# A change to a kernel

A Trainium2 kernel in raw Bass. Each change is traced through the code before it is run; then its result is given, and at the end why.

## The inputs

From the reference program:

~~~python
kernel_name = 'mk_seq_postln_d2_jaxref_r4_ca66f6'
~~~

The reference program's inputs, by name, type and shape:

~~~text
L0_attn_x: float32 [8, 1024, 256]
L0_attn_Wq: float32 [256, 256]
L0_attn_bq: float32 [256]
L0_attn_Wk: float32 [256, 256]
L0_attn_bk: float32 [256]
L0_attn_Wv: float32 [256, 256]
L0_attn_bv: float32 [256]
L0_attn_Wo: float32 [256, 256]
L0_attn_bo: float32 [256]
L0_ffn_controller: float32 [256, 16, 4]
L0_ffn_f1: float32 [256, 16, 4, 64]
L0_ffn_f2: float32 [16, 4, 64, 256]
L0_ffn_bias: float32 [16, 4, 64]
L1_attn_Wqkv: float32 [768, 256]
L1_attn_Wproj: float32 [256, 256]
L1_attn_bproj: float32 [256]
L1_ffn_router_prob: float32 [4, 512, 4]
L1_ffn_norm_w: float32 [256]
L1_ffn_norm_b: float32 [256]
L1_ffn_q_w: float32 [256, 256]
L1_ffn_q_b: float32 [256]
L1_ffn_k_w: float32 [256, 256]
L1_ffn_k_b: float32 [256]
L1_ffn_v_w: float32 [256, 256]
L1_ffn_v_b: float32 [256]
L1_ffn_o_w: float32 [256, 256]
L1_ffn_o_b: float32 [256]
~~~

## The kernel

This version passes the check below. Parts that the changes do not touch are left out, as marked.

~~~python
import itertools
from contextlib import ExitStack
import concourse.bass as bass
from concourse import mybir
f32 = mybir.dt.float32
f32r = mybir.dt.float32r
bf16 = mybir.dt.bfloat16
ACT = mybir.ActivationFunctionType
ALU = mybir.AluOpType
AX = mybir.AxisListType.X
P = 128
NSEQ, T, D = 8, 1024, 256
# ... lines 13 to 36 left out
def alone(eng):
    eng.nop(nofuse=True)
def wait_alone(eng, sem, value):
    eng.wait_ge(sem, value)
    alone(eng)
# ... lines 42 to 56 left out
    def wait(self, eng, block, n=None):
        eng.wait_ge(self.sem, self.count(block, n))
class Ring:
    def __init__(self, plan, n, emptied=None):
        self.at = {key: i for i, key in enumerate(plan)}
# ... lines 62 to 75 left out
def merged(*streams):
    keyed = [((j + 0.5) / len(s), i, step) for i, s in enumerate(streams) for j, step in enumerate(s)]
    return [step for _, _, step in sorted(keyed, key=lambda k: k[:2])]
def ahead(steps):
    return [("ahead",) + s for s in steps]
class LayerNorm:
# ... lines 82 to 94 left out
    def statistics(self, dve, x, b, use):
        self.of_tiles(dve, x, range(self.tiles))
        self.aggregate(dve, b, use)
# ... lines 98 to 100 left out
    def aggregate(self, dve, b, use):
# ... lines 102 to 105 left out
    def reciprocal_root(self, pool, b, use):
        pool.wait_ge(self.aggregated, self.count(b, use) * self.tiles)
        pool.tensor_scalar(self.mv[:, :, 1], self.mv[:, :, 1], LN_EPS, None, ALU.add).then_inc(self.var_ready, 1)
        pool.wait_ge(self.var_ready, self.count(b, use))
        pool.tensor_tensor(self.rstd[:, :], self.mv[:, :, 1], self.half[:, :], ALU.pow).then_inc(self.rstd_ready, 1)
# ... lines 111 to 126 left out
class Opening:
    def __init__(self, sb, sem):
        self.ident = sb("ident", [P, P]); self.xn = sb("xn", [P, NT, D]); self.xT = sb("xT", [P, T]); self.ones = sb("ones", [P, 32])
        self.setup = sem("setup"); self.ident_loaded = sem("ident_loaded"); self.x_loaded = Signal(sem("x_loaded"), 1, 16)
        self.ln = LayerNorm(sb, sem, "first", self.setup, 1)
        self.shift = sb("shift", [P, NT]); self.shifted = [sem("scaled"), sem("shift_ready")]
    def memsets(self, dve):
        dve.memset(self.ones[:, :], 1.0).then_inc(self.setup, 1)
        dve.memset(self.ln.half[:, :], -0.5).then_inc(self.setup, 1)
# ... lines 136 to 141 left out
    def statistics(self, dve):
        self.x_loaded.wait(dve, 0)
        self.ln.statistics(dve, self.xn, 0, 0)
    def root(self, pool):
        self.wait_memsets(pool)
        self.ln.reciprocal_root(pool, 0, 0)
        negative_mean(pool, self.ln, self.shift, self.shifted, 0)
def negative_mean(pool, ln, to, sems, X):
    pool.wait_ge(ln.rstd_ready, X + 1)
    pool.tensor_tensor(to[:, :], ln.mv[:, :, 0], ln.rstd[:, :], ALU.mult).then_inc(sems[0], 1)
    pool.wait_ge(sems[0], X + 1)
    pool.tensor_scalar(to[:, :], to[:, :], -1.0, None, ALU.mult).then_inc(sems[1], 1)
class Schedule:
    def __init__(self, steps, slotted, slots, blocks):
        self.steps, self.slots, self.blocks = steps, slots, blocks
        self.plan = [s for s in steps if s[1] in slotted]
        assert len(set(self.plan)) == len(self.plan)
        self.at = {s: i for i, s in enumerate(self.plan)}
# ... lines 160 to 191 left out
    def loop(self, eng, piece):
        def body(B):
            for step in self.steps:
                if 0 <= B + step[0] < self.blocks:
                    piece(step, B + step[0], (B + step[0]) // 2, B % 2 ^ step[0] % 2, B)
        reach = [s[0] for s in self.steps]
        for B in range(-max(reach), self.blocks - min(reach)):
            body(B)
def window_attention_layer(nc, block, semaphores, x_in, y_out, wq_in, wk_in, bq_in, bk_in, wvT, bv_in, woT, bo_in, cos_in, sin_in,
                           mask_in, maskT_in, ident_in, ident16_in, scratch):
    H, DH = 16, 16
    BT = 4
    BW = BT * P
# ... lines 205 to 218 left out
    steps = [(3, "load", 0)]
    for i in range(BT):
        on, tn = divmod(i + 3, BT)
        ot, tt = divmod(i + 1, BT)
        steps += merged([(0, "pv", NHG * i + g) for g in range(NHG)], [(on, "nat", NHG * tn + g) for g in range(NHG)],
                        begun.get(i, []))
        steps += [(0, "oT", i)]
        steps += merged([(ot, "tr", NHG * tt + g) for g in range(NHG)], [(on, "maxT", tn), (on, "place", tn), (0, "back", i)], front[i])
        if i == 2:
            steps += [(2, "stack q", 0)]
    slotted = ("xT", "q", "k", "v", "nat", "maxT", "tr", "back", "aoT", "proj")
    with ExitStack() as ctx:
# ... lines 231 to 240 left out
        xT = sb("xT", [P, 2, CH, BW])
        turned = sb("turned", [P, 4, BW])
        rot = turned[:, 0::2, :]
        as_given = [turned[:, w, :].rearrange("p (c n) -> p c n", c=CH) for w in range(2)]
        hi = sb("hi", [P, 2, 2, BW], f32r); lo = sb("lo", [P, 2, 2, BW], f32r)
# ... lines 246 to 254 left out
        ln = LayerNorm(sb, sem, "ln", setup, 1, BT)
        schedule = Schedule(steps, slotted, [ps(f"slot{i}", [P, 1024]) for i in range(3)], NBLOCK)
# ... lines 257 to 286 left out
        def _(sp):
# ... lines 288 to 299 left out
            def piece(step, X, seq, n, B):
# ... lines 301 to 303 left out
                if kind == "load" and X:
                    xT_ready.wait(sp, X - 2)
                    alone(sp)
                    x_loaded[n].by(sp.dma_start(x[:, n, :, :], block_of(x_in)))
                if kind == "again":
                    stored.wait(sp, X - 2)
                    alone(sp)
                    x_again.by(sp.dma_start(total[:, n, :, :], block_of(x_in)))
                if kind in ("split q", "split k"):
# ... lines 313 to 315 left out
                    alone(sp)
                    lo_ready.wait(sp, X, i + 1)
                    for part, source in enumerate((hi, lo)):
                        bounced[w].by(sp.dma_start(scratch[i, part, n].rearrange("(r d) s j t -> (d s j) r t", r=2),
                                                   words(source[:, i, :, :])))
                if kind in ("stack q", "stack k"):
# ... lines 322 to 324 left out
                    alone(sp)
# ... lines 326 to 331 left out
                if kind == "normalise":
                    wait_alone(sp, ln.normed, ln.done(X, 0))
# ... lines 334 to 337 left out
        def _(pool):
# ... lines 339 to 345 left out
            def piece(step, X, seq, n, B):
# ... lines 347 to 350 left out
                if kind in ("q", "k"):
                    i = "qk".index(kind)
                    turned_ready.wait(pool, X, 4 * i + 2)
                    rot_ready.by(pool.tensor_tensor(rot[:, 0, :], turned[:, 0, :], turned[:, 1, :], ALU.subtract))
                    turned_ready.wait(pool, X, 4 * i + 4)
                    rot_ready.by(pool.tensor_tensor(rot[:, 1, :], turned[:, 2, :], turned[:, 3, :], ALU.add))
                if kind in ("split q", "split k"):
# ... lines 358 to 361 left out
                    lo_ready.by(pool.tensor_tensor(lo[:, i, :, :], rot[:, :, :], hi[:, i, :, :].bitcast(f32), ALU.subtract))
                if kind == "statistics":
                    ln.reciprocal_root(pool, X, 0)
            schedule.loop(pool, piece)
        @block.scalar
        def _(act):
# ... lines 368 to 375 left out
            def piece(step, X, seq, n, B):
# ... lines 377 to 379 left out
                if kind in ("split q", "split k"):
# ... lines 381 to 383 left out
                    hi_ready.by(act.copy(hi[:, i, :, :], rot[:, :, :]))
# ... lines 385 to 406 left out
        def _(dve):
            dve.memset(V[:, :, :, :], 1.0).then_inc(setup, 1)
            dve.memset(ln.half[:, :], -0.5).then_inc(setup, 1)
# ... lines 410 to 418 left out
            def piece(step, X, seq, n, B):
                _, kind, i = step
                cols = slice(BW * n, BW * n + BW)
                if kind in ("q", "k"):
# ... lines 423 to 427 left out
                    for j, (r, table) in enumerate(((0, cos), (1, sin), (0, sin), (1, cos))):
                        turned_ready.by(dve.scalar_tensor_tensor(turned[:, j, :], s[:, BW * r:BW * r + BW],
# ... lines 430 to 458 left out
                if kind == "statistics":
                    summed.wait(dve, X)
                    ln.statistics(dve, total[:, n, :, :], X, 0)
                if kind == "normalise":
                    ln.normalise(dve, total[:, n, :, :], total[:, n, :, :], X, 0)
# ... lines 464 to 518 left out
                        for c in range(CH):
                            last = mm(s[:, BW * r:BW * r + BW], w[:, c, P * r:P * r + P], xT[:, n, c, :],
                                      start=c == 0, stop=c == CH - 1)
                if kind == "v":
                    for tt in range(BT):
                        for c in range(CH):
                            last = mm(s[:, D * tt:D * tt + D], xT[:, n, c, P * tt:P * tt + P], wv[:, c, :],
                                      start=c == 0, stop=c == CH - 1)
                if kind in ("nat", "tr"):
                    o = by_pair(s)
                    here = slice(P * tile, P * tile + P)
                    if kind == "nat":
                        reach = slice(0 if tile else 1, 2)
                        rows, table, left, right = ROWS, mask, Qs, Ks
                        moving = slice(P * (tile - 1 + reach.start), P * tile + P)
                    else:
                        reach = slice(0, 2 if tile < NT - 1 else 1)
                        rows, table, left, right = ROWS + 1, maskT, Ks, Qs
                        moving = slice(P * tile, P * (tile + reach.stop))
                    wide = reach.stop - reach.start
                    mask_ends = bool(kind == "tr" and g % 2)
                    def add_mask():
                        for half in range(2):
                            at_end = mm(o[:, half, :, reach, :], ident16[:, :],
                                        table[:, reach, :].unsqueeze(1).broadcast_to([P, 2, wide, P]),
                                        start=not mask_ends, stop=bool(mask_ends), skip_group_check=True)
                        return at_end
                    if not mask_ends:
                        add_mask()
                    for j in range(2):
                        for half in range(2):
                            r = slice(HALF * half, HALF * half + rows)
                            last = mm(o[:, half, j, reach, :].rearrange("p a q -> p (a q)"), left[r, 2 * g + j, here],
                                      right[r, 2 * g + j, moving], start=mask_ends and not j, stop=not mask_ends,
                                      skip_group_check=True, tile_position=(HALF * half, 0))
                    if mask_ends:
                        last = add_mask()
                if kind == "maxT":
                    last = nc.tensor.transpose(s[0:H, 0:P], rowmax[:, i, :, :].rearrange("p s j -> p (s j)"), ident[:, :])
                if kind == "back":
                    for gg in range(NHG):
                        last = nc.tensor.transpose(s[:, P * gg:P * gg + P], oT[:, gg, :], ident[:, :])
                if kind == "aoT":
                    for c in range(CH):
                        for tt in range(2):
                            last = nc.tensor.transpose(s[:, P * (2 * c + tt):P * (2 * c + tt) + P],
                                                       ao[:, 2 * i + tt, P * c:P * c + P], ident[:, :])
                if kind == "proj":
                    for tt in range(BT):
                        for c in range(CH):
                            last = mm(s[:, D * tt:D * tt + D], aoT[:, c, P * tt:P * tt + P], wo[:, c, :],
                                      start=c == 0, stop=c == CH - 1)
                schedule.put(step, last)
            schedule.loop(pe, piece)
def token_choice_layer(nc, block, semaphores, x_in, y_out, controller, f1_in, f2_in, f1_bias, tie_in, ident_in, scratch):
    G = 16
    E, F = 64, 64
    EH = E // 2
    TT = 2 * NT
    NG = TT * P // G
    J = P // EH
    NQ = NG // J
    CH = D // P
    TP = TT // 2
    PAIRS = EH // 2
    HB = 8
    IN = PAIRS // 2
    NC = TT // 4
    NB = NSEQ // 2
    def selection(half):
        out = [(0, "pT", half * TP)]
        for tp in range(TP):
            if tp + 1 < TP:
                out.append((0, "pT", half * TP + tp + 1))
            out.append((0, "sel", half * TP + tp))
        return out
    def experts(half):
        h, o = [(0, "h", 2 * half + n) for n in range(2)], [(0, "inter", IN * half + n) for n in range(IN)]
        return [h[0], o[0], o[1], h[1]] + o[2:]
    def combination(offset, half):
# ... lines 599 to 611 stand in the diff
        sb, ps, sem = allocators(nc, ctx, semaphores, "l0f")
        ident_loaded = sem("ident_loaded"); consts = sem("consts"); setup = sem("setup")
        f1 = sb("f1", [P, CH, E, F])
        sel = sb("sel", [P, CH, EH, NG])
        f2 = sb("f2", [P, PAIRS, D])
        hidden = sb("hidden", [P, 8, NG])
        hi = sb("hi", [P, TT, D], f32r); lo = sb("lo", [P, TT, D], f32r)
        chosen = sb("chosen", [P, 2, 2, 2, P], f32r)
        choice = sb("choice", [P, 2, NQ, G])
        best = sb("best", [P, 2, NQ])
        ident = sb("ident", [P, P])
        ctrl = sb("ctrl", [P, CH, E])
        b1 = sb("b1", [P, E // 2])
        tie = sb("tie", [P, G])
        wide = sb("wide", [P, 2 * TT, D])
        xT = wide[:, 0:TT, :].rearrange("p t d -> p (t d)").rearrange("p (c t) -> p c t", c=CH)
        x = sb("x", [P, 2, TT, D])
        spread = sb("spread", [P, 2, NQ, J, G])
        ln = LayerNorm(sb, sem, "ln", setup, 1, TT)
        schedule = Schedule(steps, slotted, [ps(f"slot{i}", [P, 1024]) for i in range(4)], NB)
        arrived = schedule.arrived
        def signal(name, per, step=1):
            return Signal(sem(name), per, step)
        f1_loaded = sem("f1_loaded"); f2_loaded = signal("f2_loaded", 2, 16)
        x_loaded = [signal(f"x_loaded{n}", 1, 16) for n in range(2)]; stored = [signal(f"stored{n}", 1, 16) for n in range(2)]
        filled = {o: signal(f"filled{o - schedule.offsets[0]}", sum(s[0] == o for s in schedule.plan))
                  for o in schedule.offsets}
        xT_even = signal("xT_even", CH); xT_odd = signal("xT_odd", CH)
        hi_ready = signal("hi_ready", 2); lo_ready = [signal(f"lo_ready{n}", 1) for n in range(2)]
        rated = signal("rated", 2); best_ready = signal("best_ready", 2); choice_ready = signal("choice_ready", 2)
        spread_ready = [signal(f"spread_ready{half}", J) for half in range(2)]
        chosen_ready = signal("chosen_ready", 4 * TP)
        sel_even = signal("sel_even", 2 * TP); sel_odd = signal("sel_odd", 2 * TP)
        hidden_even = signal("hidden_even", 2 * PAIRS); hidden_odd = signal("hidden_odd", 2 * PAIRS)
        inter_even = signal("inter_even", 2 * IN); inter_odd = signal("inter_odd", 2 * IN)
        left = [signal(f"left{half}", IN, 16) for half in range(2)]
        normed = [signal(f"normed{n}", NT) for n in range(2)]
        back = [signal(f"back{i}", 2, 16) for i in range(NC)]
        summed = signal("summed", 2 * NC)
        def reader(name):
            kind, i = name
            return {"xT": [((xT_even, xT_odd)[i % CH], i // CH + 1)], "logits": [(rated, 2)],
                    "pT": [(chosen_ready, 2 * i + 2)], "sel": [(sel_even, i + 1), (sel_odd, i + 1)],
                    "h": [(hidden_even, HB * (i + 1)), (hidden_odd, HB * (i + 1))],
                    "inter": [(inter_even, i + 1), (inter_odd, i + 1)], "out": [(summed, i + 1)]}[kind]
        schedule.signals(filled, reader)
        NCONST = 3
        NSETUP = 3
        f2_rows = f2_in.rearrange("(p e) f d -> (e f) p d", e=2)
        def hidden_free(eng, X, p):
            schedule.wait_filled(eng, X if p >= 8 else X - 1, ("inter", (p - 8) // 2 % (2 * IN)))
        def low(eng, X, n):
            part = slice(NT * n, NT * n + NT)
            hi_ready.wait(eng, X, n + 1)
            lo_ready[n].by(eng.tensor_tensor(lo[:, part, :], x[:, X % 2, part, :], words(hi[:, part, :]), ALU.subtract))
        def rescale(eng, X, tiles):
            wait_alone(eng, ln.rstd_ready, ln.count(X, 0))
            for t in tiles:
                normed[t // NT].by(eng.tensor_scalar(x[:, X % 2, t, :], x[:, X % 2, t, :], ln.mv[:, t, 0:1], ln.rstd[:, t:t + 1],
                                               ALU.subtract, ALU.mult))
        @block.sync
        def _(sp):
            sp.dma_start(ident[:, :], ident_in).then_inc(ident_loaded, 16)
            for s in (f2_loaded, *x_loaded, *stored, *left, *back):
                s.start(sp)
            def piece(step, X, seq, n, B):
                _, kind, i = step
                part = slice(NT * i, NT * i + NT)
                if kind == "load":
                    stored[i].wait(sp, X - 2)
                    alone(sp)
                    x_loaded[i].by(sp.dma_start(x[:, X % 2, part, :], tokens(x_in, 2 * X + i)))
                    if X == 0 and i == 1:
                        sp.dma_start(ctrl[:, :, :], controller.rearrange("(c p) e -> p c e", p=P)).then_inc(consts, 16)
                        sp.dma_start(b1[:, :], f1_bias).then_inc(consts, 16)
                        sp.dma_start(tie[:, :], on_all_partitions(tie_in, G)).then_inc(consts, 16)
                        for c in range(CH):
                            sp.dma_start(f1[:, c, :, :], f1_in.rearrange("(c p) e f -> p c e f", p=P)[:, c, :, :]).then_inc(f1_loaded, 16)
                if kind == "inter":
                    half, n = divmod(i, IN)
                    inter_even.wait(sp, X, i + 1)
                    alone(sp)
                    inter_odd.wait(sp, X, i + 1)
                    left[half].by(sp.dma_start(scratch[half, :, 4 * n:4 * n + 4, :], wide[:, 4 * n:4 * n + 4, :]))
                if kind == "f2":
                    schedule.wait_filled(sp, X if i else X - 1, ("inter", IN - 1 if i else 2 * IN - 1))
                    alone(sp)
                    f2_loaded.by(sp.dma_start(f2[:, :, :], f2_rows[:, PAIRS * i:PAIRS * i + PAIRS, :]))
                if kind == "gather":
                    wait_alone(sp, left[i].sem, (X + 3) * IN * 16)
                    rows = scratch[i, :, :, :].rearrange("(q j) e d -> (j e) q d", j=J)
                    for n in range(NC):
                        q = slice(NQ // NC * n, NQ // NC * (n + 1))
                        back[n].by(sp.dma_start(wide[:, q, :], rows[:, q, :]))
                if kind == "store":
                    normed[i].wait(sp, X)
                    alone(sp)
                    stored[i].by(sp.dma_start(tokens(y_out, 2 * X + i), x[:, X % 2, part, :]))
            schedule.loop(sp, piece)
        @block.gpsimd
        def _(pool):
            for s in (lo_ready[1], spread_ready[1], normed[0]):
                s.start(pool)
            pool.wait_ge(setup, NSETUP)
            def piece(step, X, seq, n, B):
                _, kind, i = step
                if kind == "lo" and (X or i):
                    low(pool, X, i)
                if (kind, i) == ("spread", 1):
                    choice_ready.wait(pool, X)
                    schedule.wait_filled(pool, X - 1, ("out", 2 * NC - 1))
                    alone(pool)
                    for ready in lo_ready:
                        ready.wait(pool, X)
                    for j in range(J):
                        rows = slice(EH * j, EH * j + EH)
                        alone(pool)
                        if j:
                            spread_ready[1].wait(pool, X, j)
# ... lines 731 to 740 stand in the diff
        def _(act):
            for s in (hi_ready, xT_even, spread_ready[0], chosen_ready, sel_even, hidden_even, inter_even):
                s.start(act)
            act.wait_ge(setup, NSETUP)
            def take_choice(X, i):
                schedule.wait_filled(act, X if i >= 2 else X - 1, ("sel", (i - 2) % (2 * TP)))
                s = arrived(act, X, schedule.by_name["pT", i])[:, 0:2 * P].rearrange("p (t n) -> p t n", t=2)
                for q in range(2):
                    rows = slice(64 * q, 64 * q + 64)
                    chosen_ready.by(act.copy(chosen[rows, i % 2, :, q, :], s[rows, :, :]))
            def piece(step, X, seq, n, B):
                _, kind, i = step
                if kind == "hi":
                    part = slice(NT * i, NT * i + NT)
                    schedule.wait_filled(act, X - 1, ("sel", 2 * TP - 1))
                    x_loaded[i].wait(act, X)
                    hi_ready.by(act.copy(hi[:, part, :], x[:, X % 2, part, :]))
                if kind == "xT" and i % CH == 0:
                    xT_even.by(act.copy(xT[:, 0, T * (i // CH):T * (i // CH) + T], arrived(act, X, step)[:, :]))
                if (kind, i) == ("spread", 0):
                    choice_ready.wait(act, X, 1)
                    alone(act)
                    schedule.wait_filled(act, X - 1, ("out", NC - 1))
                    if X == 0:
                        alone(act)
                        act.wait_ge(setup, NSETUP)
                    for j in range(J):
                        rows = slice(EH * j, EH * j + EH)
                        spread_ready[0].by(act.copy(spread[rows, 0, :, j, :], choice[rows, 0, :, :]))
                if kind == "pT":
                    take_choice(X, i)
                if kind == "sel":
                    tp = i % TP
                    s = arrived(act, X, step)[:, 0:512].rearrange("p (g e) -> p e g", e=EH)
                    if tp == 0:
                        schedule.wait_filled(act, X if i else X - 1, ("h", 1 if i else 3))
                    sel_even.by(act.copy(sel[:, 0, :, 16 * tp:16 * tp + 16], s))
                if kind == "h":
                    s = arrived(act, X, step)
                    if X == 0 and i == 0:
                        act.wait_ge(consts, 16 * NCONST)
                    for n in range(HB):
                        p = HB * i + n
                        hidden_free(act, X, p)
                        hidden_even.by(act.activation(hidden[0:64, p % 8, :], s[0:64, NG * n:NG * n + NG], ACT.Relu, bias=b1[0:64, p:p + 1]))
                if kind == "inter":
                    s = arrived(act, X, step)
                    e = 4 * (i % IN)
                    inter_even.by(act.copy(wide[:, e:e + 4:2, :], s[:, 0:512].rearrange("p (e d) -> p e d", e=2)))
            schedule.loop(act, piece)
        @block.vector
        def _(dve):
            for s in (xT_odd, rated, best_ready, choice_ready, lo_ready[0], normed[1], sel_odd, hidden_odd, inter_odd, summed):
                s.start(dve)
            dve.memset(ln.half[:, :], -0.5).then_inc(setup, 1)
            dve.memset(words(chosen[:, :, :, :, :]), 0.0).then_inc(setup, 1)
            dve.memset(spread[:, :, :, :, :], 0.0).then_inc(setup, 1)
            def mark(X, half):
                marks, top = choice[:, half, :, :], best[:, half, :]
                rated.wait(dve, X, half + 1)
                best_ready.by(dve.reduce_max(top, marks, AX))
                best_ready.wait(dve, X, half + 1)
                choice_ready.by(dve.tensor_tensor(marks, marks, top.unsqueeze(2).broadcast_to([P, NQ, G]), ALU.is_equal))
            def piece(step, X, seq, n, B):
                _, kind, i = step
                if kind == "xT" and i % CH:
                    xT_odd.by(dve.tensor_copy(xT[:, 1, T * (i // CH):T * (i // CH) + T], arrived(dve, X, step)[:, :]))
                if kind == "logits":
                    s = arrived(dve, X, step)[:, :].rearrange("p (h q t) -> p h q t", h=2, t=G)
                    if X == 0:
                        dve.wait_ge(consts, 16 * NCONST)
                    for half in range(2):
                        spread_ready[half].wait(dve, X - 1)
                        alone(dve)
                        rated.by(dve.tensor_tensor(choice[:, half, :, :], s[:, half, :, :],
                                                   tie[:, :].unsqueeze(1).broadcast_to([P, NQ, G]), ALU.add))
                    mark(X, 0)
                if kind == "second":
                    mark(X, 1)
                if kind == "aggregate":
                    ln.aggregate(dve, X, 0)
                if kind == "rescale":
                    rescale(dve, X, range(NT + 2 * i, NT + 2 * i + 2) if X + 1 < NB else ((2, 3, 4), (5, 6, 7), (8, 9, 10, 11), (12, 13, 14, 15))[i])
                if kind == "lo" and X == 0 and i == 0:
# ... lines 825 to 842 left out
                if kind == "out":
# ... lines 844 to 852 left out
                    if i >= NC:
                        summed.wait(dve, X, i + 1)
                        ln.of_tiles(dve, x[:, X % 2, :, :], range(4 * t, 4 * t + 4))
            schedule.loop(dve, piece)
        @block.tensor
        def _(pe):
# ... lines 859 to 862 left out
            def piece(step, X, seq, n, B):
# ... lines 864 to 871 left out
                if kind == "logits":
# ... lines 873 to 876 left out
                if kind == "pT" and i % TP == 0:
                    spread_ready[i // TP].wait(pe, X)
# ... lines 879 to 897 left out
                if kind == "logits":
# ... lines 899 to 904 left out
                if kind == "pT":
                    half, tp = divmod(i, TP)
                    for t in range(2):
                        q = 2 * (2 * tp + t)
                        last = nc.tensor.transpose(s[:, P * t:P * t + P],
                                                   spread[:, half, q:q + 2, :, :].rearrange("p q j t -> p (q j t)"), ident[:, :])
                if kind == "sel":
                    tp = i % TP
                    for c in range(CH):
                        for t in range(2):
                            o = s[:, 512 * c + 256 * t:512 * c + 256 * t + 256]
                            rhs = chosen[:, i % 2, t, :, :].rearrange("p q n -> p (q n)")
                            for part in (hi, lo):
                                last = mm(o, part[:, 2 * tp + t, P * c:P * c + P], rhs, start=part is hi, stop=part is lo)
# ... lines 919 to 925 left out
                if kind == "inter":
                    for n in range(2):
                        p = 2 * i + n
                        for k in range(2):
                            rows = slice(F * k, F * k + F)
                            last = mm(s[:, 512 * k + D * n:512 * k + D * n + D], hidden[rows, p % 8, :], f2[rows, p % PAIRS, :],
                                      start=True, stop=True, tile_position=(F * k, 0))
                if kind == "out":
                    half, n = divmod(i, NC)
                    for t in range(4):
                        for k in range(2):
                            q = 2 * (4 * n + t) + k
                            last = mm(s[64 * k:64 * k + 64, D * t:D * t + D],
                                      spread[:, half, q, :, :].rearrange("p j t -> p (j t)"), wide[:, q, :],
# ... lines 940 to 942 left out
        return Tail([(s.sem, s.count(NB - 1)) for s in stored], [(s.sem, s.count(0)) for s in stored],
                    [(b.sem, b.count(NB - 1)) for b in back], schedule.left())
def linear_attention_layer(nc, block, semaphores, tail, opening, x_in, y_out, wqkvT, wprojT, bproj, ident_in, head_blocks_in):
# ... lines 946 to 950 left out
    PAIRS = NT // 2
    plan = [("xT", c) for c in range(CH)] + [("q", c) for c in range(CH)] + [("kv", g) for g in range(PAIRS)]
    plan += ["state"] + [("mix", g) for g in range(PAIRS)] + [("aoT", c) for c in range(CH)] + [("proj", g) for g in range(2)]
    with ExitStack() as ctx:
# ... lines 955 to 967 left out
        class Stream:
            def __init__(self, s):
# ... lines 970 to 976 left out
                self.ln = LayerNorm(sb, sem, f"ln{s}", setup, 1)
# ... lines 978 to 998 left out
        def run(steps, b):
            for step in steps:
# ... lines 1001 to 1004 left out
        def _(sp):
# ... lines 1006 to 1012 left out
            def store(st, b):
                wait_alone(sp, st.ln.normed, st.ln.done(b, 0))
# ... lines 1015 to 1021 left out
        def _(pool):
# ... lines 1023 to 1029 left out
            def norm(st, b):
                st.ln.reciprocal_root(pool, b, 0)
# ... lines 1032 to 1077 left out
        def _(dve):
            for st in streams:
                dve.memset(st.v1[:, :, :, P:P + 1], 1.0).then_inc(setup, 1)
                dve.memset(st.ln.half[:, :], -0.5).then_inc(setup, 1)
# ... lines 1082 to 1115 left out
            def residual(st, b):
# ... lines 1117 to 1122 left out
                st.ln.statistics(dve, st.sum, b, 0)
            def norm(st, b):
# ... lines 1125 to 1127 left out
                st.ln.normalise(dve, st.y, st.sum, b, 0)
# ... lines 1129 to 1211 left out
        return Tail([(st.stored, 16 * last + 32) for st in streams], [], [(st.biased, last + 1) for st in streams],
                    [[(st.summed, 2 * last + 4)] for st in streams], [(st.ln.rstd_ready, last + 1) for st in streams],
                    [(st.ln.normed, st.ln.done(last, 0)) for st in streams])
def nested_width_attention_layer(nc, block, semaphores, tail, opening, x_in, y_out, q_wT, q_b, k_wT, k_b, v_wT, v_b, o_wT, o_b, norm_w, norm_b, scratch):
# ... lines 1216 to 1220 left out
    BATCHES = [[(h, 0) for h in range(4)], [(h, 0) for h in range(4, 8)], [(h, 1) for h in range(4)],
               [(0, 2), (1, 2), (0, 3)]]
    UNITS = [u for batch in BATCHES for u in batch]
    FIRST = [sum(len(b) for b in BATCHES[:i]) for i in range(len(BATCHES))]
    NU, NB = len(UNITS), len(BATCHES)
    NSTAGE = 2 * NB
    HKT, SKT = NT // 2, NT // 4
    TR = [(FIRST[i] + u, half) for i in range(NB) for half in range(2) for u in range(len(BATCHES[i]))]
    OF_UNIT = [i for i in range(NB) for _ in BATCHES[i]]
    USED = {(c, "k"): T for c in range(2)} | {(0, "q"): T, (1, "q"): QW}
    PROJECTIONS = [("k", 0), ("q", 0), ("k", 1), ("q", 1)]
    front = {0: [(1, "xT", 0), (1, "xT", 1), (1, "xT", 2), (1, "k", 0)],
# ... lines 1233 to 1236 left out
             5: [(-1, "rescale", 0), (1, "stack q", 1), (-1, "rescale", 1), (1, "v", 1), (-1, "rescale", 2), (-1, "rescale", 3)],
# ... lines 1238 to 1240 left out
    steps = []
    for s in range(NSTAGE):
# ... lines 1243 to 1250 left out
        row = merged(nat[:len(nat) // 2], tr[:2]) + pv[:2] + merged(nat[len(nat) // 2:], tr[2:]) + pv[2:]
        row = merged(row, front[s])
# ... lines 1253 to 1258 left out
        else:
            summing = (0, "norms", i - 1) if i else (-1, "norms", NB - 1)
            row += [(summing[0], "sum", summing[2]), (o, "mT", part // 2)]
            placing = o, part // 2
        steps += row
    slotted = ("xT", "k", "q", "v", "nat", "mT", "tr", "out")
    with ExitStack() as ctx:
# ... lines 1266 to 1268 left out
        first_ln, shift, shifted, x_loaded = opening.ln, opening.shift, opening.shifted, opening.x_loaded
# ... lines 1270 to 1272 left out
        xT = [opening.xT, sb("xT1", [P, QW])]
        hi = sb("hi", [P, T], f32r); lo = sb("lo", [P, T], f32r)
# ... lines 1275 to 1287 left out
        schedule = Schedule(steps, slotted, [ps(f"slot{i}", [P, 1024]) for i in range(3)], NSEQ)
# ... lines 1289 to 1302 left out
        max_done = signal("max_done", 2 * NU); maxT_ready = signal("maxT_ready", NB)
        placed = [signal(f"placed{i}", NB // 2, 16) for i in range(2)]
        exp_done = signal("exp_done", 2 * NU); pv_done = signal("pv_done", 2 * NB)
        halved = signal("halved", NU); add_done = signal("add_done", NU); sum_done = signal("sum_done", NB)
        recip_ready = signal("recip_ready", 2 * NB); ao_ready = signal("ao_ready", 2 * (NB + 1))
# ... lines 1308 to 1313 left out
        def split_in(X, p):
            if X or p != 1:
                return hi, lo
# ... lines 1317 to 1321 left out
        def at_end(X, b):
            return X == NSEQ - 1 and b == NB - 1
        NFIRST, NCONST = 6, 4
        @block.sync
        def _(sp):
            def load(X):
                for r in xT_ready:
                    r.wait(sp, X - 1)
                alone(sp)
# ... lines 1331 to 1338 left out
            def piece(step, X, seq, n, B):
# ... lines 1340 to 1342 left out
                if kind == "again":
                    stored.wait(sp, X - 1)
                    alone(sp)
                    x_again.by(sp.dma_start(total[:, :, :], tokens(x_in, X)))
                if kind in ("k", "q"):
# ... lines 1348 to 1352 left out
                    alone(sp)
# ... lines 1354 to 1358 left out
                if kind in ("stack k", "stack q"):
# ... lines 1360 to 1362 left out
                    alone(sp)
# ... lines 1364 to 1380 left out
                if (kind, i) == ("rescale", 3):
# ... lines 1382 to 1386 left out
        def _(pool):
# ... lines 1388 to 1397 left out
            def piece(step, X, seq, n, B):
                _, kind, i = step
                if (kind, i) == ("statistics", 3) and X:
                    first_ln.reciprocal_root(pool, X, 0)
# ... lines 1402 to 1410 left out
                if kind == "add" and not at_end(X, OF_UNIT[i]):
# ... lines 1412 to 1414 left out
                    sum_done.wait(pool, X if b else X - 1, b if b else NB)
# ... lines 1416 to 1418 left out
                if kind == "root":
                    own_ln.reciprocal_root(pool, X, 0)
# ... lines 1421 to 1423 left out
        def _(act):
# ... lines 1425 to 1437 left out
            def normalise(ln, by, ready, part, X, tiles):
                wait_alone(act, ready, X + 1)
                for t in tiles:
                    act.activation(part[:, t, :], part[:, t, :], ACT.Identity, bias=by[:, t:t + 1], scale=ln.rstd[:, t:t + 1]).then_inc(ln.normed, 1)
            def piece(step, X, seq, n, B):
                _, kind, i = step
                if kind == "rescale":
# ... lines 1445 to 1473 left out
                if kind == "tr":
# ... lines 1475 to 1477 left out
                    if u == FIRST[b]:
                        pv_done.wait(act, X if b else X - 1, 2 * ((b - 1) % NB) + half + 1)
                    behind = (FIRST[b - 1] if b else FIRST[NB - 1]) + min(u - FIRST[b] + 1, len(BATCHES[b - 1]))
# ... lines 1481 to 1484 left out
        def _(dve):
# ... lines 1486 to 1498 left out
            def piece(step, X, seq, n, B):
                _, kind, i = step
                if kind == "statistics" and X:
# ... lines 1502 to 1504 left out
                    if i == 3:
                        first_ln.aggregate(dve, X, 0)
# ... lines 1507 to 1529 left out
                if kind == "mT":
                    units = 2 * len(BATCHES[i])
                    s = arrived(dve, X, step)
                    placed[i % 2].wait(dve, X - (i < 2), (i + 2) % NB // 2 + 1)
# ... lines 1534 to 1549 left out
                if kind == "finish":
# ... lines 1551 to 1553 left out
                    if i == 3:
                        own_ln.aggregate(dve, X, 0)
            schedule.loop(dve, piece)
        @block.tensor
        def _(pe):
# ... lines 1559 to 1565 left out
            def piece(step, X, seq, n, B):
                _, kind, i = step
                parity = X % 2
                if kind == "pv":
# ... lines 1570 to 1574 left out
                    if kt == 0:
                        ao_ready.wait(pe, X - (b < 2), (6, 2 * (NB + 1), 2, 4)[b])
# ... lines 1577 to 1669 left out
def four_layers(nc, x, wq, wk, bq, bk, wv, bv, wo, bo, cos, sin, mask, maskT, ident, ident16,
                controller, f1, f2, f1_bias, tie, wqkv, wproj, bproj, head_blocks,
                q_w, q_b, k_w, k_b, v_w, v_b, o_w, o_b, norm_w, norm_b, out):
    def dram(name, shape):
        return nc.dram_tensor(name, shape, f32, kind="Internal").ap()
# ... lines 1675 to 1680 left out
    with ExitStack() as counting, ExitStack() as kept:
        semaphores = Semaphores(nc, counting)
        with nc.Block() as block:
            tail = token_choice_layer(nc, block, semaphores, x1, x2, controller, f1, f2, f1_bias, tie, ident,
# ... lines 1685 to 1696 left out
    before = lambda key, query: np.where(key >= query, 0.0, blocked)
# ... lines 1698 to 1739 left out
~~~

## The check

Each version is built for the chip and then run in the instruction-level simulator with its race detector on. The run must end, and the outputs must be finite and agree with the reference within bounds. A version can fail by a data race, a semaphore race, a deadlock, NaN or inf, wrong values, a read of memory that it has not written, or a refusal by the build. The simulator fills memory that was never written with NaN and refuses most reads of bytes that still belong to an earlier tile. The race detector takes semaphore waits and drains, with what follows from them, as order. Queue order serves between TensorE's matmuls and transposes, except in the row-tile case below; on another engine it does not order a compute instruction's write after an earlier compute instruction's read, whatever the distance. It also counts as data races, when nothing orders them, two engines on one PSUM bank and 32-partition quadrant, reads included; two matmuls from different row tiles of one tiling mode into one bank and quadrant; and two Pool instructions in which different Q7 cores both read or both write the same 16 partitions, the cores being counted from each operand's start partition. A wait on an engine's compute instruction covers its earlier compute instructions. Most reads of SBUF or PSUM bytes last written under another tensor's name are refused, padding included.

## Change 1, to the kernel above

~~~diff
--- before.py
+++ after.py
@@ -599,13 +599,13 @@
         return [(offset, "out", NC * half + n) for n in range(NC)]
     s, e, late = selection(0), experts(0), combination(-1, 1)
     turned = selection(1)[:2]
-    steps = [(-1, "gather", 1), (0, "f2", 0)] + s[2:11] + merged(s[11:], late[:3]) + [late[3], (0, "spread", 1)]
-    steps += e[:1] + [(-1, "aggregate", 0)] + e[1:5] + [(-1, "rescale", 0), e[5], (-1, "rescale", 1), e[6], (-1, "rescale", 2), e[7],
-                                                        (-1, "rescale", 3), turned[0], e[8], turned[1], e[9]]
+    steps = [(-1, "gather", 1), (0, "f2", 0)] + s[2:] + e[:1] + late + [(-1, "aggregate", 0), (0, "spread", 1)]
+    steps += e[1:4] + [(-1, "rescale", 0), e[4], (-1, "rescale", 1), e[5], (-1, "rescale", 2), e[6], (-1, "rescale", 3), e[7], turned[0],
+                       e[8], turned[1], e[9]]
     steps += [(-1, "store", 1), (-1, "store", 0), (0, "gather", 0), (1, "load", 0), (1, "load", 1), (0, "f2", 1)]
     s, e, early = selection(1), experts(1), combination(0, 0)
-    steps += s[2:14] + merged(s[14:], early[:1]) + [early[1], (1, "xT", 0), (1, "xT", 1), early[2], (1, "xT", 2), (1, "xT", 3), early[3]]
-    steps += [(1, "logits", 0), (1, "spread", 0)] + e[:4] + [(1, "second", 0)] + e[4:6] + [(1, "hi", 0), (1, "lo", 0)] + e[6:8]
+    steps += s[2:] + e[:1] + early + [(1, "xT", n) for n in range(4)] + [(1, "logits", 0), (1, "spread", 0)]
+    steps += e[1:4] + [(1, "second", 0)] + e[4:6] + [(1, "hi", 0), (1, "lo", 0)] + e[6:8]
     steps += [(1, "hi", 1), (1, "lo", 1), (1, "pT", 0), e[8], (1, "pT", 1), e[9]]
     slotted = ("xT", "logits", "pT", "sel", "h", "inter", "out")
     with ExitStack() as ctx:
@@ -731,10 +731,11 @@
                             alone(pool)
                         spread_ready[1].by(pool.tensor_copy(spread[rows, 1, :, j, :], choice[rows, 1, :, :]))
                 if kind == "aggregate":
+                    ln.reciprocal_root(pool, X, 0)
+                if (kind, i) == ("rescale", 0):
                     if X + 1 < NB:
                         spread_ready[1].wait(pool, X + 1)
                         alone(pool)
-                    ln.reciprocal_root(pool, X, 0)
                     rescale(pool, X, range(NT) if X + 1 < NB else range(2))
             schedule.loop(pool, piece)
         @block.scalar
~~~

### Trace

1. Hunks in order.
 - First half of `steps`: all of `s[2:]` runs, then `e[:1]` (h 0), the four `late` outs of X-1 and `aggregate`. `spread 1` now follows them, and the inters and rescales shift.
 - Second half: `s[2:]`, h 2, all four `early` outs, then xT 0..3, logits, spread 0, `e[1:4]`. This touches PSUM slot order, `wide`, `hidden` and `x`.
 - Pool: `reciprocal_root` stays at `aggregate`. The `spread_ready[1]` wait and the pool rescale move to `("rescale", 0)`. These touch `ln.mv`, `ln.rstd`, `x` and `normed[0]`.

2. Constants: TT=16, NG=128, J=4, NQ=32, IN=8, NC=4, TP=8. `selection` has 16 entries, so `s[2:]` is sel 0, pT 2, sel 1, and so on to sel 7. `e` is h, inter, inter, h, then six inters; `e[:1]`, `e[1:4]`, `e[4]`..`e[9]` cover the ten once. The second half is likewise complete. The plan keeps 4+1+16+16+4+16+8 = 65 entries, none repeated, so the uniqueness assert holds.

3. `wide`, first half. Does inter 0 overwrite `wide[:, 0:4]` before a late out reads q 0..7? Inter 0 is `e[1]`, after all of `late`. The act copy goes through `arrived`, and TensorE matmuls complete in program order as the Trainium skill's TensorE page states, so the outs have been read. H 0, moved ahead, writes only `hidden`.

4. `wide`, second half. xT occupies slots 0..15; early outs n=0,1 read q 0..15. Both precede xT 0 on PE, and the copies wait for xT to arrive. Inter 8 writes slots 0..3 after logits has consumed xT on PE. Gather 1 waits for `left[1]`, hence for inters 8..15. Gather 0 waits for `left[0]`, whose inters follow `late`, so the reuse of `back[n]` cannot meet an unmet late wait.

5. `hidden` and `sel`. H 0 uses p 0..7, waiting for inters 12..15 of X-1. H 2 uses p 16..23, waiting for inters 4..7. All lie earlier in the plan. Sel 8 overwrites `sel` only after `("h", 1)`, which is `e[3]` and earlier too.

6. Slots. Four slots of 1024 fp32 fill the eight banks. At B=0 the four late outs are absent, so inter 0, inter 1, h 1 and inter 2 have missing predecessors. At the last block xT and logits are absent: `e[4]` goes back over logits, then xT 0, to early 0. The old order also required a double skip there: `e[1]` back over xT 2 and xT 0. The tracking code is omitted; the printed lines show a general plan and no constant tied to positions.

7. Pool trip B=0: no `aggregate` or `rescale` because X=-1. After spread 1 comes `low(pool, 1, 0)`. Can its cores meet the spread copies, which start at partition 32j? `hi_ready` for X=1 follows `("sel", 15)` of block 0, and PE's pT 8 waited for `spread_ready[1]`. That chain orders it.

8. Pool trip B=1: root for X=0 on 128 partitions, then the spread copies. Copy j=0 starts at partition 0, so cores 0 and 1 keep their own partitions. Copy j=1 starts at 32, where core 2 served the root; `spread_ready[1].wait(pool, X, j)` waits for copy 0, which covers the root. Copy j=3 to the rescale: `spread_ready[1].wait(pool, X + 1)` still stands directly before it, followed by `alone`.

9. Trip B=NB: no spread. Root waits for `aggregated`, its pow waits for `var_ready`, and rescale tiles 0,1 wait for `rstd_ready`. DVE takes tiles 2..15. No tile is missing or doubled.

10. Does the earlier root overwrite `rstd` still read by DVE's previous rescale? `aggregated` of X comes from DVE after that rescale. DVE overwriting `mv` before pool's previous rescale ends: that rescale precedes pool's `lo_ready[1]` increment, which feeds sel and then the outs before aggregate.

11. Cycle search. Pool spread 1 now follows root, which waits for DVE aggregate, which waits for the late outs. Those need gather 1 and earlier sels, none of which needs spread 1 of B. PE first needs it at `turned[0]`, later. Spread 1 waits for `("out", 7)` of X-1, already in the plan. SP's store waits for `normed`, fed by rescales that wait only for spread 1 and root; the next load follows. No cycle appears.

12. Forecast: the riskiest new adjacency is root followed by the quadrant copies on Pool, closed by the wait on copy j=0, with `spread_ready[1]` guarding the rescale. The remaining doubt is the omitted slot tracking and the hidden body of DVE's `out`. A pass is expected.

Verdict before the run: it passes the check (chance of passing: 86 in 100).

### Result

The version passed the check. It also gave the right result on a Trainium2 chip.

## Why change 1 passed

A near version failed with a data race:

~~~text
RaceCondition: Serialization hazard (Pool instruction with Q7 core 0 reading SBUF partitions 96-111 then Pool instruction with Q7 core 6 reading SBUF partitions 96-111): the earlier instruction is Pool instruction #164 and engine Pool is only synchronized with Pool instructions through #163 when the current instruction issues; two Q7 cores both reading, or both writing, the same 16 SBUF partitions at the same time can corrupt data and hang the Pool engine (seen on trn2 hardware). Make the Pool engine wait for the earlier instruction's completion before it issues the current one.
Earlier instruction:
[cut]
~~~

From that version to this one:

~~~diff
--- before.py
+++ after.py
@@ -734,4 +734,7 @@
                     ln.reciprocal_root(pool, X, 0)
                 if (kind, i) == ("rescale", 0):
+                    if X + 1 < NB:
+                        spread_ready[1].wait(pool, X + 1)
+                        alone(pool)
                     rescale(pool, X, range(NT) if X + 1 < NB else range(2))
             schedule.loop(pool, piece)
~~~

The change puts `(-1, "aggregate", 0)` before `(0, "spread", 1)`, so Pool now runs the root, then the four quadrant copies, then the rescale. The copies take `rows = slice(EH * j, EH * j + EH)` with EH = 32. Copy j=3 starts at partition 96, so its core 0 reads 96-111. The rescale starts at partition 0, so its core 6 reads 96-111.

The in-loop `spread_ready[1].wait(pool, X, j)` covers copies only up to j=2. The wait in `rescale` on `ln.rstd_ready` is met by the root, which is now older than the copies. Only `spread_ready[1].wait(pool, X + 1)`, moved to the head of `("rescale", 0)`, covers copy j=3. Before the change it stood before the root, which then followed the copies.

The near version lacks exactly that wait and its `alone(pool)`. Its message fits: #164 is likely copy j=3, #163 copy j=2, and the later instruction likely the first rescale; the message names neither.

The root-to-copy side holds because copy j=0 keeps the root's cores, and the wait before j=1 covers copy 0 and everything earlier.

The deciding rule comes from the check's text and the message: two Q7 cores, counted from the operand's start, may not both read the same 16 partitions unordered. The Trainium skill's GPSIMD page agrees that consecutive Pool instructions are no barrier between cores.

The trace in hindsight. Step 8 decided it: it names the copy j=3 to rescale pair, the wait before it, and the root-to-copy pair.

Step 6 is false where it says "`e[1]` back over xT 2 and xT 0". Counting the old slotted order back by fours from `e[1]` gives xT 3, then xT 0. The double skip itself stands.

The counts in steps 2, 5 and 9 recount correctly: 65 plan entries, inters 12..15 and 4..7, DVE tiles 2..15 at the end.

Step 10 is incomplete for the last block. After Pool's rescale of X = NB - 2 there is no further `lo` step, so its `lo_ready[1]` chain does not cover the last aggregate. What likely covers it is SP, which waits for `normed[0]` in `(-1, "store", 0)` before it issues `(0, "gather", 0)`, whose data the later outs need.

Step 6 rests on omitted slot tracking, and step 10 on omitted PE waits for `lo_ready`. The pass settles both doubts, and the omitted DVE `out` body, for the checker. The chip run gave the right result.

To carry over. When a Pool step with full-partition operands is moved across copies that start at other quadrants, check that a wait that covers the last copy, directly or through other engines, or an explicit drain still stands between that copy and the next full-partition instruction, since a semaphore met by an older instruction does not cover it.
